# A change to a kernel

A Trainium2 kernel in raw Bass. Each change is traced through the code before it is run; then its result is given, and at the end why.

## The inputs

The reference program's inputs, by name, type and shape:

~~~text
x: float32 [32, 112, 512]
ctx_2048: float32 [32, 375, 512]
mask_Bx1xSxS2_ff0: float32 [32, 1, 112, 375]
L0_xattn_Wq: float32 [512, 512]
L0_xattn_bq: float32 [512]
L0_xattn_Wk: float32 [512, 128]
L0_xattn_bk: float32 [128]
L0_xattn_Wv: float32 [512, 128]
L0_xattn_bv: float32 [128]
L0_xattn_Wo: float32 [512, 512]
L0_xattn_bo: float32 [512]
L0_xattn_gamma: float32 [512]
L0_xattn_beta: float32 [512]
L1_xattn_Wq: float32 [512, 512]
L1_xattn_bq: float32 [512]
L1_xattn_Wk: float32 [512, 128]
L1_xattn_bk: float32 [128]
L1_xattn_Wv: float32 [512, 128]
L1_xattn_bv: float32 [128]
L1_xattn_Wo: float32 [512, 512]
L1_xattn_bo: float32 [512]
L1_xattn_gamma: float32 [512]
L1_xattn_beta: float32 [512]
~~~

## The kernel

This version passes the check below. Parts that the changes do not touch are left out, as marked.

~~~python
import concourse.bass as bass
from concourse import mybir
from contextlib import ExitStack
F32 = mybir.dt.float32
BF16 = mybir.dt.bfloat16
U32 = mybir.dt.uint32
I32 = mybir.dt.int32
ALU = mybir.AluOpType
ACT = mybir.ActivationFunctionType
AX_X = mybir.AxisListType.X
B, S, S2, D = 32, 112, 375, 512
NH, NKV, HD = 32, 8, 16
NG = NH // NKV
LAYERS = 2
PAR = 2
P = 128
DC = D // P
KC = 3
KCS = S2 // KC
GL = NG * S
SCALE = float(HD) ** -0.5
EPS = 1e-6
LOWEST = -3.0e38
UNITS = LAYERS * B // PAR
PER = B // PAR
TERMS = [(0, 0), (0, 1), (1, 0), (1, 1), (0, 2), (2, 0)]
NT = len(TERMS)
KT = NT * HD
PARTS = 3
KM = KT + PARTS
MLOADS = 4
MROW = B * S * S2 // (MLOADS * KCS)
BLOADS = 4
BROW = B * S * S2 // (BLOADS * P)
assert MROW * MLOADS * KCS == B * S * S2 == BROW * BLOADS * P
PIECES = 12
HALF = PIECES // 2
PAIRS = NH // 2
PAIRS_AT = [2, 1, 2, 2, 0, 1, 1, 1, 2, 2, 1, 1]
PAIR0 = [sum(PAIRS_AT[:k]) for k in range(PIECES + 1)]
HH = NH // 2
NSTACK = 2 * NT
assert KCS * KC == S2 and PAIR0[-1] == PAIRS and KM <= P and PAIR0[7] >= PAIRS // 2
def units(p, i):
    main = i
    ahead = i + p
    post = i - 1 + p
    proj = i + 1
    stored = i - 1
    return main, ahead, post, proj, stored
def exists(p, i):
    return tuple(0 <= n < UNITS for n in units(p, i))
def layers(p, i):
    return tuple(0 if n < PER else 1 for n in units(p, i))
def starts_layer(p, i):
    return isinstance(i, int) and (p, i) == (0, PER - 1)
def need(eng, sem, value):
    if isinstance(value, int) and value <= 0:
        return
    eng.wait_ge(sem, value)
def piece(k):
    half, chunk, pair = k // HALF, (k % HALF) // 2, k % 2
    return chunk, [4 * half + 2 * pair + j for j in range(2)]
def cross_attention_two_layers(nc, xT_d, x_d, ctxT_d, mask_d, mflat_d, W, out):
    y_d = nc.dram_tensor("y_mid", (B, S, D), F32, kind="Internal").ap()
    yT_d = nc.dram_tensor("yT_mid", (B, P, DC * S), F32, kind="Internal").ap()
    mbits_d = mflat_d.rearrange("n p m -> (n p m)").rearrange("(n p m) -> n p m", n=BLOADS, p=P)
    with ExitStack() as ctx:
        def sb(name, shape, dt=F32):
            return ctx.enter_context(nc.sbuf_tensor(name, shape, dt))
        def ps(name, shape, dt=F32):
            return ctx.enter_context(nc.psum_tensor(name, shape, dt))
        def sem(name):
            return ctx.enter_context(nc.semaphore(name))
        def two(make, name, *a):
            return [make(f"{name}{n}", *a) for n in range(2)]
        wq = two(sb, "wq", [P, DC, NG, P])
        wk = two(sb, "wk", [P, DC, P])
# ... lines 79 to 82 left out
        bk = two(sb, "bk", [P, 1])
# ... lines 84 to 87 left out
        ident = sb("ident", [P, P])
        ident4 = sb("ident4", [S, NG, S])
        negident = sb("negident", [S, S], BF16)
# ... lines 91 to 95 left out
        mcol = sb("mcol", [P, 1])
        mrow = sb("mrow", [1, 2])
        mflag = sb("mflag", [1, 1], I32)
        ctxT = two(sb, "ctxT", [P, DC, S2])
        xT = two(sb, "xT", [P, DC, S])
        xin = two(sb, "xin", [S, D])
        mask = two(sb, "mask", [S, S2])
        qf = sb("qf", [P, GL])
        qr = sb("qr", [P, GL])
        qp = sb("qp", [P, PARTS, GL], BF16)
        kf = sb("kf", [P, S2])
        kr = sb("kr", [P, S2])
        kp = two(sb, "kp", [P, PARTS, S2], BF16)
        qs = two(sb, "qs", [P, NKV, GL], BF16)
        ks = two(sb, "ks", [P, NKV, S2], BF16)
        vs = two(sb, "vs", [KCS, KC, NKV, HD, 2])
        scratch = sb("scratch", [S, 2, S2])
        mx = two(sb, "mx", [S, NH])
        mr = sb("mr", [S, HH])
        mp = sb("mp", [S, PARTS, HH], BF16)
        mT = sb("mT", [PARTS * HH, S], BF16)
        probs = sb("probs", [P, PIECES, 2, GL])
        mbits = probs[:, :, :, :].rearrange("p a b c -> p (a b c)").bitcast(U32)
        oraw = [sb(f"oraw{h}", [P, GL]) for h in range(2)]
        oc = sb("oc", [P, GL])
        osum = sb("osum", [P, GL])
        orec = sb("orec", [P, GL])
        on = sb("on", [P, GL])
        res = sb("res", [S, D])
        tsum = sb("tsum", [S, D])
# ... lines 126 to 131 left out
        yT = sb("yT", [P, DC, S])
        sc = ps("sc", [P, 2, 512])
        ms = [ps(f"ms{h}", [P, 2, 512]) for h in range(2)]
        pv = ps("pv", [P, 512])
        job = ps("job", [P, 512])
# ... lines 137 to 141 left out
        ids = sem("ids")
        idd = sem("idd")
        warm_set = sem("warm_set")
        flag_col = sem("flag_col")
        flag_row = sem("flag_row")
        flag_ok = sem("flag_ok")
# ... lines 148 to 155 left out
        t_ps = two(sem, "t_ps")
        mt_ps = two(sem, "mt_ps")
        k_evac = two(sem, "k_evac")
# ... lines 159 to 168 left out
        yT_ready = two(sem, "yT_ready")
# ... lines 170 to 179 left out
        pv_evac = [two(sem, f"pv_evac{p}") for p in range(2)]
# ... lines 181 to 191 left out
        yT_out = two(sem, "yT_out")
        NK, NQ, NW = 2, 2, (6, 10)
        block = ctx.enter_context(nc.Block())
        @block.sync
        def _(sp):
            def count(value):
                return value if isinstance(value, int) else sp.snap(value)
            def batch(p, n, layer):
                return count(2 * n + p - B * layer)
            def load_ctx(p, n, layer):
                b, before = batch(p, n, layer), count(n)
                need(sp, v_ps[p], before)
                need(sp, k_ps[p], before)
                sp.dma_start(ctxT[p][:, :, :].rearrange("p a b -> p (a b)"), ctxT_d[b]).then_inc(ctx_in[p], 16)
            def load_mask(p, n, layer):
                b, before = batch(p, n, layer), count(PIECES * n)
                need(sp, sc_ps[p], before)
                sp.dma_start(mask[p][:, :], mask_d[b]).then_inc(mask_in[p], 16)
            def load_xT(p, n, layer):
                b, before = batch(p, n, layer), count(n)
                turned = count(16 * (n - PER) + 16) if layer == 1 else 0
                need(sp, q_ps[p], before)
                need(sp, yT_out[p], turned)
                src = xT_d if layer == 0 else yT_d
                sp.dma_start(xT[p][:, :, :].rearrange("p a b -> p (a b)"), src[b]).then_inc(xT_in[p], 16)
            def load_x(p, n, layer):
                b, before, half = batch(p, n, layer), count(n), count(PIECES * n + HALF)
                stored = count(16 * (n - PER) + 16) if layer == 1 else 0
                sp.wait_ge(sc_ps[p], half)
                need(sp, res_ready[p], before)
                need(sp, y_out[p], stored)
                src = x_d if layer == 0 else y_d
                sp.dma_start(xin[p][:, :], src[b]).then_inc(x_in[p], 16)
            def store_y(p, n, layer):
                b, made = batch(p, n, layer), count(n + 1)
                sp.wait_ge(y_ready[p], made)
                dst = y_d if layer == 0 else out
                sp.dma_start(dst[b], y[p][:, :]).then_inc(y_out[p], 16)
            def store_yT(p, n):
                b, made = batch(p, n, 0), count(n + 1)
                sp.wait_ge(yT_ready[p], made)
                sp.dma_start(yT_d[b], yT[:, :, :].rearrange("p a b -> p (a b)")).then_inc(yT_out[p], 16)
            def stack_terms(p, h, dst, src, which, of=range(PARTS)):
                for t, parts in enumerate(TERMS):
                    if parts[which] not in of:
                        continue
                    sp.dma_start(dst[HD * t:HD * t + HD, 4 * h:4 * h + 4, :].rearrange("d g n -> d (g n)"),
                                 src[64 * h:64 * h + 64, parts[which], :]).then_inc(stack[p][h], 16)
            def max_rows(p, h, value):
                sp.wait_ge(mt_evac[p], value)
                sp.dma_start(qs[p][KT:KM, 4 * h:4 * h + 4, :].rearrange("p g n -> p (g n)"), mT[:, :])\
                  .then_inc(m_rows[p][h], 16)
            def outputs(p, h, value):
                sp.wait_ge(pv_evac[p][h], value)
                sp.dma_start(osum[64 * h:64 * h + 64, :], oraw[h][1::2, :]).then_inc(sum_in[p], 16)
                sp.dma_start(oc[64 * h:64 * h + 64, :], oraw[h][0::2, :]).then_inc(o_in[p], 16)
            def slot(p, i, has, lay):
                main, ahead, post, proj, stored = units(p, i)
                m_ok, a_ok, p_ok, j_ok, s_ok = has
# ... lines 251 to 298 left out
            def load_rows(L):
                for dst, key in ((bv, "bv"), (bo, "bo"), (gamma, "gamma"), (beta, "beta")):
                    n = dst[L].shape[0]
                    sp.dma_start(dst[L][:, :], W[L][key].to_broadcast([n, dst[L].shape[1]])).then_inc(w_in[L], 16)
            def load_wk(L, landed):
                sp.dma_start(wk[L][:, :, :].rearrange("p a b -> p (a b)"), W[L]["Wk"]).then_inc(landed, 16)
                sp.dma_start(bk[L][:, :], W[L]["bk"]).then_inc(landed, 16)
            def load_wq(L, landed):
                sp.dma_start(wq[L][:, :, :, :].rearrange("p a b c -> p (a b c)"), W[L]["Wq"]).then_inc(landed, 16)
                sp.dma_start(bq[L][:, :], W[L]["bq"]).then_inc(landed, 16)
            def load_wvo(L):
                sp.dma_start(wv[L][:, :, :].rearrange("p a b -> p (a b)"), W[L]["Wv"]).then_inc(w_in[L], 16)
                sp.dma_start(wo[L][:, :, :].rearrange("p a b -> p (a b)"), W[L]["Wo"]).then_inc(w_in[L], 16)
# ... lines 312 to 323 left out
            for p in range(PAR):
                sp.wait_ge(y_out[p], 16 * UNITS)
        @block.gpsimd
        def _(pool):
            nc.gpsimd.memset(ident[:, :], 0.0).then_inc(ids, 1)
            nc.gpsimd.memset(ident4[:, :, :], 0.0).then_inc(ids, 1)
            nc.gpsimd.memset(negident[:, :], 0.0).then_inc(ids, 1)
            nc.gpsimd.memset(zero[:, :], 0.0).then_inc(ids, 1)
            nc.gpsimd.memset(neghalf[:, :], -0.5).then_inc(ids, 1)
            pool.wait_ge(ids, 5)
            nc.gpsimd.affine_select(out=ident[:, :], in_=ident[:, :], compare_op=ALU.not_equal, fill=1.0,
                                    base=0, pattern=[[-1, P]], channel_multiplier=1).then_inc(idd, 1)
            nc.gpsimd.affine_select(out=ident4[:, :, :], in_=ident4[:, :, :], compare_op=ALU.not_equal, fill=1.0,
                                    base=0, pattern=[[0, NG], [-1, S]], channel_multiplier=1).then_inc(idd, 1)
            nc.gpsimd.affine_select(out=negident[:, :], in_=negident[:, :], compare_op=ALU.not_equal, fill=-1.0,
                                    base=0, pattern=[[-1, S]], channel_multiplier=1).then_inc(idd, 1)
            def slot(p, i, has, lay):
                main, ahead, post, proj, stored = units(p, i)
                m_ok, a_ok, p_ok, j_ok, s_ok = has
                o = 1 - p
                if starts_layer(p, i):
                    pool.wait_ge(w_in[1], 16 * NW[1])
                def max_parts(u, h, n, before):
                    cols = mx[u][:, HH * h:HH * h + HH]
                    done = 4 * (2 * n + h)
                    pool.wait_ge(max_done[u], PAIRS * n + PAIRS // 2 * (h + 1))
                    if before is not None:
                        pool.wait_ge(mt_ps[before[0]], before[1])
                    nc.gpsimd.tensor_tensor(mp[:, 0, :], cols, zero[:, :].to_broadcast([S, HH]), ALU.add).then_inc(m_part[u], 1)
                    pool.wait_ge(m_part[u], done + 1)
                    nc.gpsimd.tensor_tensor(mr[:, :], cols, mp[:, 0, :], ALU.subtract).then_inc(m_part[u], 1)
                    pool.wait_ge(m_part[u], done + 2)
                    nc.gpsimd.tensor_tensor(mp[:, 1, :], mr[:, :], zero[:, :].to_broadcast([S, HH]), ALU.add).then_inc(m_part[u], 1)
                    pool.wait_ge(m_part[u], done + 3)
                    nc.gpsimd.tensor_tensor(mp[:, 2, :], mr[:, :], mp[:, 1, :], ALU.subtract)\
                      .then_inc(m_part[u], 1)
                def weighted(h):
                    cols = slice(GL // 2 * h, GL // 2 * (h + 1))
                    if h == 0:
                        pool.wait_ge(o_in[o], 32 * (post + 1))
                    pool.wait_ge(o_rec[o], 4 * post + 2 * h + 2)
                    nc.gpsimd.tensor_tensor(on[:, cols], oc[:, cols], orec[:, cols], ALU.mult).then_inc(on_ready[o], 1)
                if m_ok:
                    max_parts(p, 1, main, (p, 2 * main + 1))
                if s_ok:
                    pool.wait_ge(ln[p], 3 * (stored + 1))
                    nc.gpsimd.tensor_tensor(rstd[:, :], veps[:, :], neghalf[:, :], ALU.pow).then_inc(rs_ready[p], 1)
                if p_ok:
                    pool.wait_ge(x_in[o], 16 * (post + 1))
                    if s_ok:
                        pool.wait_ge(o_evac[p], stored + 1)
                    nc.gpsimd.tensor_tensor(res[:, :], xin[o][:, :], bo[lay[2]][:, :], ALU.add).then_inc(res_ready[o], 1)
                if j_ok:
                    pool.wait_ge(k_p1[p], proj + 1)
                    nc.gpsimd.tensor_tensor(kr[:, :], kf[:, :], kp[p][:, 0, :], ALU.subtract).then_inc(k_r[p], 1)
                    pool.wait_ge(k_p2[p], proj + 1)
                    nc.gpsimd.tensor_tensor(kp[p][:, 2, :], kr[:, :], kp[p][:, 1, :], ALU.subtract).then_inc(k_p3[p], 1)
                if p_ok:
                    weighted(0)
                if a_ok:
                    max_parts(o, 0, ahead, (p, 2 * main + 2) if m_ok else None)
                if j_ok:
                    for h in range(2):
                        cols = slice(GL // 2 * h, GL // 2 * (h + 1))
                        pool.wait_ge(q_p1[p], 2 * proj + h + 1)
                        nc.gpsimd.tensor_tensor(qr[:, cols], qf[:, cols], qp[:, 0, cols], ALU.subtract)\
                          .then_inc(q_r[p], 1)
                if p_ok:
                    weighted(1)
                if j_ok:
                    for h in range(2):
                        cols = slice(GL // 2 * h, GL // 2 * (h + 1))
                        pool.wait_ge(q_p2[p], 2 * proj + h + 1)
                        nc.gpsimd.tensor_tensor(qp[:, 2, cols], qr[:, cols], qp[:, 1, cols], ALU.subtract)\
                          .then_inc(q_p3[p], 1)
            pool.wait_ge(w_in[0], 16 * NW[0])
            run(pool, slot)
        @block.scalar
        def _(act):
            def slot(p, i, has, lay):
# ... lines 404 to 406 left out
                if starts_layer(p, i):
                    act.wait_ge(w_in[1], 16 * NW[1])
                    act.wait_ge(consts, 3)
                def exp(k):
                    if not m_ok:
                        return
                    act.wait_ge(sc_ps[p], PIECES * main + k + 1)
                    if k == 0 and p_ok:
                        act.wait_ge(pv_ps[o], 2 * post + 1)
                    if k == HALF and p_ok:
                        act.wait_ge(pv_ps[o], 2 * post + 2)
                    nc.scalar.activation(probs[0:KCS, k, :, :], sc[0:KCS, :, 0:GL], ACT.Exp)\
                      .then_inc(exp_done[p], 1)
                def pv_out(u, h, n, before):
                    act.wait_ge(pv_ps[u], 2 * n + h + 1)
                    if before is not None:
                        need(act, sum_in[1 - u], 32 * before)
                        need(act, o_in[1 - u], 32 * before)
                    nc.scalar.copy(oraw[h][:, :], pv[:, 0:GL]).then_inc(pv_evac[u][h], 1)
                def m_out(u, h, n, before):
                    act.wait_ge(mt_ps[u], 2 * n + h + 1)
                    if before is not None:
                        need(act, m_rows[before[0]][1 - h], 16 * before[1])
                    nc.scalar.copy(mT[:, :], job[0:PARTS * HH, 0:S]).then_inc(mt_evac[u], 1)
                for k in range(PIECES):
                    exp(k)
                    if k == 0 and p_ok:
                        pv_out(o, 1, post, post + o)
                    if k == 4 and j_ok:
                        act.wait_ge(k_ps[p], proj + 1)
                        if a_ok:
                            act.wait_ge(k_r[o], ahead + 1)
                        if m_ok:
                            act.wait_ge(stack[p][0], 16 * NSTACK * (main + 1))
                            act.wait_ge(stack[p][1], 16 * NSTACK * (main + 1))
                        nc.scalar.activation(kf[:, :], job[:, 0:S2], ACT.Identity, bias=bk[lay[3]][:, 0:1])\
                          .then_inc(k_evac[p], 1)
                        act.wait_ge(k_evac[p], proj + 1)
                        nc.scalar.copy(kp[p][:, 0, :], kf[:, :]).then_inc(k_p1[p], 1)
                    if k == 3 and m_ok:
                        m_out(p, 1, main, (p, main + 1))
                    if k == 5 and j_ok:
                        act.wait_ge(k_r[p], proj + 1)
                        nc.scalar.copy(kp[p][:, 1, :], kr[:, :]).then_inc(k_p2[p], 1)
                    if k == 6 and j_ok:
                        act.wait_ge(q_ps[p], proj + 1)
                        if a_ok:
                            act.wait_ge(q_r[o], 2 * (ahead + 1))
                            act.wait_ge(stack[o][0], 16 * NSTACK * (ahead + 1))
                            act.wait_ge(stack[o][1], 16 * NSTACK * (ahead + 1))
                        for c in range(NG):
                            nc.scalar.activation(qf[:, S * c:S * c + S], job[:, S * c:S * c + S], ACT.Identity,
                                                 bias=bqs[lay[3]][:, c:c + 1], scale=SCALE).then_inc(q_evac[p], 1)
                        for h in range(2):
                            cols = slice(GL // 2 * h, GL // 2 * (h + 1))
                            act.wait_ge(q_evac[p], NG * proj + 2 * h + 2)
                            nc.scalar.copy(qp[:, 0, cols], qf[:, cols]).then_inc(q_p1[p], 1)
                    if k == 7 and m_ok:
                        pv_out(p, 0, main, main + p if p_ok else None)
                    if k == 7 and s_ok and lay[4] == 0:
                        act.wait_ge(t_ps[p], stored + 1)
                        if not isinstance(stored, int) or 2 * stored + p > 0:
                            need(act, yT_out[o], 16 * (stored + p))
                        nc.scalar.copy(yT[:, :, :].rearrange("p a b -> p (a b)"), job[:, 0:GL])\
                          .then_inc(yT_ready[p], 1)
                    if k == 8 and a_ok:
                        m_out(o, 0, ahead, (p, main + 1) if m_ok else None)
                    if k == 8 and j_ok:
                        for h in range(2):
                            cols = slice(GL // 2 * h, GL // 2 * (h + 1))
                            act.wait_ge(q_r[p], 2 * proj + h + 1)
                            nc.scalar.copy(qp[:, 1, cols], qr[:, cols]).then_inc(q_p2[p], 1)
            act.wait_ge(warm_set, 1)
            nc.scalar.activation(warm[:, :], warm[:, :], ACT.Exp)
            act.wait_ge(w_k, 16 * NK)
            act.wait_ge(consts, 2)
            run(act, slot)
        @block.vector
        def _(dve):
            nc.vector.memset(warm[:, :], 0.0).then_inc(warm_set, 1)
            for p in range(PAR):
                nc.vector.memset(qs[p][:, :, :].bitcast(U32), 0)
                nc.vector.memset(ks[p][:, :, :], 1.0)
                last = nc.vector.memset(vs[p][:, :, :, :, 1], 1.0)
            last.then_inc(consts, 1)
            dve.wait_ge(w_q, 16 * NQ)
            nc.vector.tensor_scalar(bqs[0][:, :], bq[0][:, :], SCALE, None, ALU.mult).then_inc(consts, 1)
            for n in range(BLOADS):
                dve.wait_ge(mf_in[n], 16)
                nc.vector.tensor_reduce(mcols[:, n:n + 1], mbits[:, BROW * n:BROW * (n + 1)], AX_X, ALU.max).then_inc(flag_col, 1)
            dve.wait_ge(flag_col, BLOADS)
            nc.vector.tensor_reduce(mcol[:, :], mcols[:, :], AX_X, ALU.max).then_inc(flag_col, 1)
            dve.wait_ge(flag_row, 1)
            nc.vector.tensor_reduce(mrow[:, 0:1], pv[0:1, 0:P], AX_X, ALU.max).then_inc(flag_ok, 1)
            dve.wait_ge(flag_ok, 1)
            nc.vector.tensor_scalar(mflag[:, :], mrow[:, 0:1], 0.0, None, ALU.is_gt).then_inc(flag_ok, 1)
            dve.wait_ge(w_in[0], 16 * NW[0])
            def slots(masked):
                def slot(p, i, has, lay):
                    main, ahead, post, proj, stored = units(p, i)
                    m_ok, a_ok, p_ok, j_ok, s_ok = has
                    o = 1 - p
                    if starts_layer(p, i + 1):
                        dve.wait_ge(w_in[1], 16 * NW[1])
                        nc.vector.tensor_scalar(bqs[1][:, :], bq[1][:, :], SCALE, None, ALU.mult).then_inc(consts, 1)
                    def maximum(j):
                        dve.wait_ge(ms_ps[o], PAIRS * ahead + j + 1)
                        if masked:
                            nc.vector.tensor_tensor(scratch[:, :, :], ms[j % 2][0:S, :, 0:S2],
                                                    mask[o][:, :].unsqueeze(1).to_broadcast([S, 2, S2]), ALU.add)\
                              .then_inc(m_masked[o], 1)
                            dve.wait_ge(m_masked[o], PAIRS * ahead + j + 1)
                            nc.vector.tensor_reduce(mx[o][:, 2 * j:2 * j + 2], scratch[:, :, :], AX_X, ALU.max)\
                              .then_inc(max_done[o], 1)
                            dve.wait_ge(max_done[o], PAIRS * ahead + j + 1)
                        else:
                            nc.vector.tensor_reduce(mx[o][:, 2 * j:2 * j + 2], ms[j % 2][0:S, :, 0:S2], AX_X, ALU.max)\
                              .then_inc(max_done[o], 1)
                    def values():
                        dve.wait_ge(v_ps[o], ahead + 1)
                        if p_ok:
                            dve.wait_ge(pv_ps[o], 2 * (post + 1))
                        nc.vector.tensor_tensor(
                            vs[o][:, :, :, :, 0], job[0:KCS, 0:KC * P].rearrange("p (c g d) -> p c g d", c=KC, d=HD),
                            bv[lay[1]][:, :].rearrange("p (g d) -> p g d", d=HD).unsqueeze(1)
                            .to_broadcast([KCS, KC, NKV, HD]), ALU.add).then_inc(v_ready[o], 1)
                    def reciprocal(n):
                        if n == 0:
                            dve.wait_ge(sum_in[o], 32 * (post + 1))
                        nc.vector.reciprocal(orec[:, S * n:S * n + S], osum[:, S * n:S * n + S])\
                          .then_inc(o_rec[o], 1)
                    def residual():
                        dve.wait_ge(o_ps[p], stored + 1)
                        dve.wait_ge(res_ready[p], stored + 1)
                        nc.vector.tensor_tensor(tsum[:, :], job[0:S, 0:D], res[:, :], ALU.add)\
                          .then_inc(o_evac[p], 1)
                    def statistics():
                        dve.wait_ge(o_evac[p], stored + 1)
                        nc.vector.bn_stats(stats[:, :], tsum[:, :]).then_inc(ln[p], 1)
                    def deviation():
                        dve.wait_ge(ln[p], 3 * stored + 1)
                        nc.vector.memset(pause[:, :], 0.0)
                        nc.vector.bn_aggr(mv[:, :], stats[:, :]).then_inc(ln[p], 1)
                        dve.wait_ge(ln[p], 3 * stored + 2)
                        nc.vector.tensor_scalar(veps[:, :], mv[:, 1:2], EPS, None, ALU.add).then_inc(ln[p], 1)
                    def centred():
                        nc.vector.scalar_tensor_tensor(out=zg[:, :], in0=tsum[:, :], scalar=mv[:, 0:1], in1=gamma[lay[4]][:, :],
                                                       op0=ALU.subtract, op1=ALU.mult).then_inc(zg_ready[p], 1)
                    def result_rows():
                        dve.wait_ge(rs_ready[p], stored + 1)
                        dve.wait_ge(zg_ready[p], stored + 1)
                        need(dve, y_out[p], 16 * stored)
                        if not isinstance(stored, int) or 0 < stored <= PER:
                            need(dve, t_ps[p], stored if lay[4] == 0 else PER)
                        nc.vector.scalar_tensor_tensor(out=y[p][:, :], in0=zg[:, :], scalar=rstd[:, 0:1], in1=beta[lay[4]][:, :],
                                                       op0=ALU.mult, op1=ALU.add).then_inc(y_ready[p], 1)
                    for k in range(PIECES):
                        if k == 0 and a_ok and masked:
                            dve.wait_ge(mask_in[o], 16 * (ahead + 1))
                        if k == 7 and a_ok and not masked:
                            dve.wait_ge(mask_in[o], 16 * (ahead + 1))
                        for step in range(max(PAIRS_AT[k], 1)):
                            if a_ok and step < PAIRS_AT[k]:
                                maximum(PAIR0[k] + step)
                            if k == 0 and step == 0 and s_ok:
                                residual()
                            if k == 1 and s_ok:
                                statistics()
                                deviation()
                            if k == 2 and step == 0 and a_ok:
                                values()
                            if k == 2 and step == 1 and s_ok:
                                centred()
                            if k == 3 and step == 0 and s_ok:
                                result_rows()
                            if k == 4 and p_ok:
                                reciprocal(0)
                            if k == 5 and p_ok:
                                reciprocal(1)
                            if k == 6 and p_ok:
                                reciprocal(2)
                            if k == 7 and p_ok:
                                reciprocal(3)
                return slot
            dve.wait_ge(flag_ok, 2)
            any_mask = dve.value_load(mflag[0:1, 0:1], min_val=0, max_val=1)
            with dve.If(any_mask == 0):
# ... lines 594 to 597 left out
        def _(pe):
            def slots(masked):
                def slot(p, i, has, lay):
# ... lines 601 to 603 left out
                    if starts_layer(p, i):
                        pe.wait_ge(w_in[1], 16 * NW[1])
                    job_free = [(o_evac[p], stored + 1) if s_ok else (mt_evac[p], 2 * main + 1) if m_ok else None]
                    def take_job_bank():
                        if job_free[0] is not None:
                            pe.wait_ge(*job_free[0])
                    def scores(k):
                        chunk, groups = piece(k)
                        if k == 0 or k == HALF:
                            pe.wait_ge(m_rows[p][k // HALF], 16 * (main + 1))
                        if k > 0:
                            pe.wait_ge(exp_done[p], PIECES * main + k)
                        elif p_ok:
                            pe.wait_ge(exp_done[o], PIECES * (post + 1))
                        rows = slice(KCS * chunk, KCS * chunk + KCS)
                        for j, g in enumerate(groups):
                            last = nc.tensor.matmul(sc[0:KCS, j, 0:GL], ks[p][0:KM, g, rows], qs[p][0:KM, g, :],
                                                    start=True, stop=not masked)
                            if masked:
                                last = nc.tensor.matmul(sc[0:KCS, j, 0:GL], mask[p][:, rows],
                                                        ident4[:, :, :].rearrange("p c l -> p (c l)"),
                                                        start=False, stop=True)
                        last.then_inc(sc_ps[p], 1)
                    def maximum(j):
                        if j % (PAIRS // 2) == 0:
                            pe.wait_ge(stack[o][2 * j // PAIRS], 16 * NSTACK * (ahead + 1))
                        if j >= 2:
                            pe.wait_ge(max_done[o], PAIRS * ahead + j - 1)
                        elif m_ok:
                            pe.wait_ge(max_done[p], PAIRS * main + PAIRS - 1 + j)
                        for n in range(2):
                            g, c = (2 * j + n) // NG, (2 * j + n) % NG
                            last = nc.tensor.matmul(ms[j % 2][0:S, n, 0:S2], qs[o][0:KT, g, S * c:S * c + S], ks[o][0:KT, g, :],
                                                    start=True, stop=True)
                        last.then_inc(ms_ps[o], 1)
                    def values(u, h, n, before):
                        if h == 0:
                            pe.wait_ge(v_ready[u], n + 1)
                        if before is not None:
                            need(pe, pv_evac[before[0]][1 - h], before[1])
                        for chunk in range(KC):
                            pe.wait_ge(exp_done[u], PIECES * n + HALF * h + 2 * chunk + 2)
                            for j in range(4):
                                last = nc.tensor.matmul(pv[32 * j:32 * j + 32, 0:GL],
                                                        vs[u][:, chunk, 4 * h + j, :, :].rearrange("s d two -> s (d two)"),
                                                        probs[0:KCS, HALF * h + 2 * chunk + j // 2, j % 2, :],
                                                        start=(chunk == 0), stop=(chunk == KC - 1))
                        last.then_inc(pv_ps[u], 1)
                    def max_columns(u, h, n):
                        take_job_bank()
                        pe.wait_ge(m_part[u], 4 * (2 * n + h + 1))
                        nc.tensor.matmul(job[0:PARTS * HH, 0:S], mp[:, :, :].rearrange("p a b -> p (a b)"), negident[:, :],
                                         start=True, stop=True).then_inc(mt_ps[u], 1)
                        job_free[0] = (mt_evac[u], 2 * n + h + 1)
                    def project_values(chunks):
                        if 0 in chunks:
                            take_job_bank()
                        for c in chunks:
                            for t in range(DC):
                                last = nc.tensor.matmul(job[0:KCS, P * c:P * c + P], ctxT[o][:, t, KCS * c:KCS * c + KCS],
                                                        wv[lay[1]][:, t, :], start=(t == 0), stop=(t == DC - 1))
                        if KC - 1 in chunks:
                            last.then_inc(v_ps[o], 1)
                            job_free[0] = (v_ready[o], ahead + 1)
                    def project_keys(chunks):
                        if 0 in chunks:
                            take_job_bank()
                            pe.wait_ge(ctx_in[p], 16 * (proj + 1))
                        for t in chunks:
                            last = nc.tensor.matmul(job[:, 0:S2], wk[lay[3]][:, t, :], ctxT[p][:, t, :],
                                                    start=(t == 0), stop=(t == DC - 1))
                        if DC - 1 in chunks:
                            last.then_inc(k_ps[p], 1)
                            job_free[0] = (k_evac[p], proj + 1)
                    def project_outputs(heads):
                        if 0 in heads:
                            take_job_bank()
                            pe.wait_ge(on_ready[o], 2 * post + 1)
                        if 2 in heads:
                            pe.wait_ge(on_ready[o], 2 * post + 2)
                        for c in heads:
                            last = nc.tensor.matmul(job[0:S, 0:D], on[:, S * c:S * c + S], wo[lay[2]][:, c, :],
                                                    start=(c == 0), stop=(c == NG - 1))
                        if NG - 1 in heads:
                            last.then_inc(o_ps[o], 1)
                            job_free[0] = (o_evac[o], post + 1)
                    def transpose_rows():
                        take_job_bank()
                        pe.wait_ge(y_ready[p], stored + 1)
                        for t in range(DC):
                            last = nc.tensor.transpose(job[:, S * t:S * t + S], y[p][:, P * t:P * t + P], ident[0:S, 0:S])
                        last.then_inc(t_ps[p], 1)
                        job_free[0] = (yT_ready[p], stored + 1)
                    def project_queries(heads):
                        if 0 in heads:
                            take_job_bank()
                            pe.wait_ge(xT_in[p], 16 * (proj + 1))
                        for c in heads:
                            for t in range(DC):
                                last = nc.tensor.matmul(job[:, S * c:S * c + S], wq[lay[3]][:, t, c, :], xT[p][:, t, :],
                                                        start=(t == 0), stop=(t == DC - 1))
                        if NG - 1 in heads:
                            last.then_inc(q_ps[p], 1)
                            job_free[0] = (q_evac[p], NG * (proj + 1))
                    for k in range(PIECES):
                        pairs = iter(range(PAIR0[k], PAIR0[k + 1]) if a_ok else ())
                        def next_maximum():
                            for j in [j for _, j in zip(range(1), pairs)]:
                                maximum(j)
                        if m_ok:
                            scores(k)
                        next_maximum()
                        if k == 0 and p_ok:
                            values(o, 1, post, (o, post + 1))
                        if k == 1 and a_ok:
                            project_values((0, 1))
                        if k == 2 and a_ok:
                            project_values((2,))
                        if k == 3 and m_ok:
                            max_columns(p, 1, main)
                        if k == 4 and j_ok:
                            project_keys((1, 2, 3))
                        if k == 5 and j_ok:
                            project_queries((0, 1))
                        if k == 6 and j_ok:
                            project_queries((2, 3))
                        if k == 7 and m_ok:
                            values(p, 0, main, (o, post + 1) if p_ok else None)
                        if k == 7 and s_ok and lay[4] == 0:
                            transpose_rows()
                        if k == 8 and a_ok:
                            max_columns(o, 0, ahead)
                        if k == 9 and p_ok:
                            project_outputs((0,))
                        if k == 10 and p_ok:
                            project_outputs((1, 2))
                        if k == 11 and p_ok:
                            project_outputs((3,))
                        next_maximum()
                        if k == 3 and j_ok:
                            project_keys((0,))
                return slot
            pe.wait_ge(idd, 3)
            pe.wait_ge(w_k, 16 * NK)
            pe.wait_ge(w_q, 16 * NQ)
            slots(False)(*FIRST, exists(*FIRST), layers(*FIRST))
            pe.wait_ge(idd, 3)
            pe.wait_ge(flag_col, BLOADS + 1)
            nc.tensor.transpose(pv[0:1, 0:P], mcol[:, :], ident[:, :]).then_inc(flag_row, 1)
            pe.wait_ge(w_in[0], 16 * NW[0])
            pe.wait_ge(flag_ok, 2)
            any_mask = pe.value_load(mflag[0:1, 0:1], min_val=0, max_val=1)
            with pe.If(any_mask == 0):
                run(pe, slots(False), after=FIRST)
            with pe.Else():
                run(pe, slots(True), after=FIRST)
FIRST = (0, -1)
def run(eng, slot, after=None):
    def at(i):
        for p in range(PAR):
            if (p, i) != after:
                slot(p, i, exists(p, i), layers(p, i))
    def loop(first, end, layer):
        with eng.Fori(first, end) as i:
            for p in range(PAR):
                slot(p, i, (True,) * 5, (layer,) * 5)
# ... lines 770 to 777 left out
def kernel(**inputs):
# ... lines 779 to 783 left out
    def put(name, a):
        a = np.ascontiguousarray(a)
        arrays["in_" + name] = a
        return nc.dram_tensor("in_" + name, a.shape, mybir.dt.from_np(a.dtype), kind="ExternalInput").ap()
# ... lines 788 to 795 left out
    W = []
# ... lines 797 to 811 left out
    out = nc.dram_tensor("out", (B, S, D), F32, kind="ExternalOutput").ap()
# ... lines 813 to 816 left out
~~~

## The check

Each version is built for the chip and then run in the instruction-level simulator with its race detector on. The run must end, and the outputs must be finite and agree with the reference within bounds. A version can fail by a data race, a semaphore race, a deadlock, NaN or inf, wrong values, a read of memory that it has not written, or a refusal by the build. The simulator fills memory that was never written with NaN and refuses most reads of bytes that still belong to an earlier tile.

## Change 1, to the kernel above

~~~diff
--- before.py
+++ after.py
@@ -112,7 +112,8 @@
         scratch = sb("scratch", [S, 2, S2])
         mx = two(sb, "mx", [S, NH])
         mr = sb("mr", [S, HH])
-        mp = sb("mp", [S, PARTS, HH], BF16)
+        mwide = sb("mwide", [S, P], BF16)
+        mp = mwide[:, 0:PARTS * HH].rearrange("p (a b) -> p a b", a=PARTS)
         mT = sb("mT", [PARTS * HH, S], BF16)
         probs = sb("probs", [P, PIECES, 2, GL])
         mbits = probs[:, :, :, :].rearrange("p a b c -> p (a b c)").bitcast(U32)
@@ -330,7 +331,8 @@
             nc.gpsimd.memset(negident[:, :], 0.0).then_inc(ids, 1)
             nc.gpsimd.memset(zero[:, :], 0.0).then_inc(ids, 1)
             nc.gpsimd.memset(neghalf[:, :], -0.5).then_inc(ids, 1)
-            pool.wait_ge(ids, 5)
+            nc.gpsimd.memset(mwide[:, :], 0.0).then_inc(ids, 1)
+            pool.wait_ge(ids, 6)
             nc.gpsimd.affine_select(out=ident[:, :], in_=ident[:, :], compare_op=ALU.not_equal, fill=1.0,
                                     base=0, pattern=[[-1, P]], channel_multiplier=1).then_inc(idd, 1)
             nc.gpsimd.affine_select(out=ident4[:, :, :], in_=ident4[:, :, :], compare_op=ALU.not_equal, fill=1.0,
@@ -439,7 +441,7 @@
                         if m_ok:
                             act.wait_ge(stack[p][0], 16 * NSTACK * (main + 1))
                             act.wait_ge(stack[p][1], 16 * NSTACK * (main + 1))
-                        nc.scalar.activation(kf[:, :], job[:, 0:S2], ACT.Identity, bias=bk[lay[3]][:, 0:1])\
+                        nc.scalar.activation(kf[:, :], pv[:, 0:S2], ACT.Identity, bias=bk[lay[3]][:, 0:1])\
                           .then_inc(k_evac[p], 1)
                         act.wait_ge(k_evac[p], proj + 1)
                         nc.scalar.copy(kp[p][:, 0, :], kf[:, :]).then_inc(k_p1[p], 1)
@@ -448,6 +450,12 @@
                     if k == 5 and j_ok:
                         act.wait_ge(k_r[p], proj + 1)
                         nc.scalar.copy(kp[p][:, 1, :], kr[:, :]).then_inc(k_p2[p], 1)
+                    if k == 6 and s_ok and lay[4] == 0:
+                        act.wait_ge(t_ps[p], stored + 1)
+                        if not isinstance(stored, int) or 2 * stored + p > 0:
+                            need(act, yT_out[o], 16 * (stored + p))
+                        nc.scalar.copy(yT[:, :, :].rearrange("p a b -> p (a b)"), pv[:, 0:GL])\
+                          .then_inc(yT_ready[p], 1)
                     if k == 6 and j_ok:
                         act.wait_ge(q_ps[p], proj + 1)
                         if a_ok:
@@ -463,13 +471,7 @@
                             nc.scalar.copy(qp[:, 0, cols], qf[:, cols]).then_inc(q_p1[p], 1)
                     if k == 7 and m_ok:
                         pv_out(p, 0, main, main + p if p_ok else None)
-                    if k == 7 and s_ok and lay[4] == 0:
-                        act.wait_ge(t_ps[p], stored + 1)
-                        if not isinstance(stored, int) or 2 * stored + p > 0:
-                            need(act, yT_out[o], 16 * (stored + p))
-                        nc.scalar.copy(yT[:, :, :].rearrange("p a b -> p (a b)"), job[:, 0:GL])\
-                          .then_inc(yT_ready[p], 1)
-                    if k == 8 and a_ok:
+                    if k == 7 and a_ok:
                         m_out(o, 0, ahead, (p, main + 1) if m_ok else None)
                     if k == 8 and j_ok:
                         for h in range(2):
@@ -570,7 +572,6 @@
                                 maximum(PAIR0[k] + step)
                             if k == 0 and step == 0 and s_ok:
                                 residual()
-                            if k == 1 and s_ok:
                                 statistics()
                                 deviation()
                             if k == 2 and step == 0 and a_ok:
@@ -636,11 +637,17 @@
                             last = nc.tensor.matmul(ms[j % 2][0:S, n, 0:S2], qs[o][0:KT, g, S * c:S * c + S], ks[o][0:KT, g, :],
                                                     start=True, stop=True)
                         last.then_inc(ms_ps[o], 1)
-                    def values(u, h, n, before):
-                        if h == 0:
+                    def values(u, h, n):
+                        if h == 1:
+                            pe.wait_ge(pv_evac[u][0], n + 1)
+                        else:
                             pe.wait_ge(v_ready[u], n + 1)
-                        if before is not None:
-                            need(pe, pv_evac[before[0]][1 - h], before[1])
+                            if s_ok and lay[4] == 0:
+                                pe.wait_ge(yT_ready[p], stored + 1)
+                            elif j_ok:
+                                pe.wait_ge(k_evac[p], proj + 1)
+                            elif p_ok:
+                                pe.wait_ge(pv_evac[o][1], post + 1)
                         for chunk in range(KC):
                             pe.wait_ge(exp_done[u], PIECES * n + HALF * h + 2 * chunk + 2)
                             for j in range(4):
@@ -652,7 +659,7 @@
                     def max_columns(u, h, n):
                         take_job_bank()
                         pe.wait_ge(m_part[u], 4 * (2 * n + h + 1))
-                        nc.tensor.matmul(job[0:PARTS * HH, 0:S], mp[:, :, :].rearrange("p a b -> p (a b)"), negident[:, :],
+                        nc.tensor.matmul(job[:, 0:S], mwide[:, :], negident[:, :],
                                          start=True, stop=True).then_inc(mt_ps[u], 1)
                         job_free[0] = (mt_evac[u], 2 * n + h + 1)
                     def project_values(chunks):
@@ -667,14 +674,14 @@
                             job_free[0] = (v_ready[o], ahead + 1)
                     def project_keys(chunks):
                         if 0 in chunks:
-                            take_job_bank()
+                            if p_ok:
+                                pe.wait_ge(pv_evac[o][1], post + 1)
                             pe.wait_ge(ctx_in[p], 16 * (proj + 1))
                         for t in chunks:
-                            last = nc.tensor.matmul(job[:, 0:S2], wk[lay[3]][:, t, :], ctxT[p][:, t, :],
+                            last = nc.tensor.matmul(pv[:, 0:S2], wk[lay[3]][:, t, :], ctxT[p][:, t, :],
                                                     start=(t == 0), stop=(t == DC - 1))
                         if DC - 1 in chunks:
                             last.then_inc(k_ps[p], 1)
-                            job_free[0] = (k_evac[p], proj + 1)
                     def project_outputs(heads):
                         if 0 in heads:
                             take_job_bank()
@@ -688,12 +695,14 @@
                             last.then_inc(o_ps[o], 1)
                             job_free[0] = (o_evac[o], post + 1)
                     def transpose_rows():
-                        take_job_bank()
+                        if j_ok:
+                            pe.wait_ge(k_evac[p], proj + 1)
+                        elif p_ok:
+                            pe.wait_ge(pv_evac[o][1], post + 1)
                         pe.wait_ge(y_ready[p], stored + 1)
                         for t in range(DC):
-                            last = nc.tensor.transpose(job[:, S * t:S * t + S], y[p][:, P * t:P * t + P], ident[0:S, 0:S])
+                            last = nc.tensor.transpose(pv[:, S * t:S * t + S], y[p][:, P * t:P * t + P], ident[0:S, 0:S])
                         last.then_inc(t_ps[p], 1)
-                        job_free[0] = (yT_ready[p], stored + 1)
                     def project_queries(heads):
                         if 0 in heads:
                             take_job_bank()
@@ -714,7 +723,7 @@
                             scores(k)
                         next_maximum()
                         if k == 0 and p_ok:
-                            values(o, 1, post, (o, post + 1))
+                            values(o, 1, post)
                         if k == 1 and a_ok:
                             project_values((0, 1))
                         if k == 2 and a_ok:
@@ -725,20 +734,16 @@
                             project_keys((1, 2, 3))
                         if k == 5 and j_ok:
                             project_queries((0, 1))
+                        if k == 6 and s_ok and lay[4] == 0:
+                            transpose_rows()
                         if k == 6 and j_ok:
                             project_queries((2, 3))
                         if k == 7 and m_ok:
-                            values(p, 0, main, (o, post + 1) if p_ok else None)
-                        if k == 7 and s_ok and lay[4] == 0:
-                            transpose_rows()
-                        if k == 8 and a_ok:
+                            values(p, 0, main)
+                        if k == 7 and a_ok:
                             max_columns(o, 0, ahead)
-                        if k == 9 and p_ok:
-                            project_outputs((0,))
-                        if k == 10 and p_ok:
-                            project_outputs((1, 2))
-                        if k == 11 and p_ok:
-                            project_outputs((3,))
+                        if k >= 8 and p_ok:
+                            project_outputs((k - 8,))
                         next_maximum()
                         if k == 3 and j_ok:
                             project_keys((0,))
~~~

### Trace

1. The diff in order.
- `mp` becomes a view of `mwide` [112, 128] BF16, columns 0 to 47.
- Pool adds a memset of `mwide`, and its wait on `ids` goes from 5 to 6.
- ACT reads keys from `pv` instead of `job`.
- The `yT` copy moves to k=6 and reads `pv`; `m_out(o, 0, ...)` moves to k=7.
- DVE runs `statistics` and `deviation` at k=0 after `residual`.
- PE `values` gets new waits, and `max_columns` writes `job[:, 0:S]` from all of `mwide`.
- `project_keys` and `transpose_rows` write `pv`, drop `take_job_bank()` and no longer set `job_free`.
- Transposes move to k=6, `max_columns(o, 0, ahead)` to k=7, and output projections to k=8..11.

2. `mwide`. Columns 48..127 are written only by the memset. Six memsets increment `ids`, and Pool waits for 6 before the `affine_select`s that raise `idd`; PE waits `idd` 3. Pool's `m_part` writes also follow that wait. The view splits 48 columns as 3 × 16, so `mp[:, 2, :]` is columns 32..47. The matmul has K=112, M=128, N=112: legal, and 448 bytes of one bank. ACT reads rows 0..47 only; the added rows are finite zeros. SBUF grows by 160 bytes per partition. This closes.

3. DVE at k=0: `residual` increments `o_evac`, `statistics` waits for it, and `deviation` waits on its own `ln` counts 3·stored+1 and +2. All three run at step 0 only, so the counts still rise by 3 per unit. `centred` at k=2 still follows `veps`. No wait there needs a later DVE instruction.

4. `job` without keys and transposes. In a middle slot the users are `project_values` (k=1,2), `max_columns(p,1)` (k=3), `project_queries` (k=5,6), `max_columns(o,0)` (k=7) and outputs (k=8..11). Each first use calls `take_job_bank()`, and `job_free` becomes v_ready, mt_evac 2·main+2, q_evac, mt_evac 2·ahead+1, o_evac. The tuple `(k - 8,)` gives heads 0, 1, 2, 3; head 0 waits on `on_ready` 2·post+1 and head 2 on 2·post+2. The chain is whole.

5. Does a middle slot deadlock at k=6 or k=7? PE issues scores(6), transposes after `k_evac` (ACT k=4) and `y_ready` (DVE k=3), then the last queries. ACT performs exp(6), the `yT` copy, then the query evacuation. PE scores(7) needs exp(6), already ahead of those. `values(p, 0, main)` needs `yT_ready` and exp pieces 0..5, all earlier on ACT. `max_columns(o, 0, ahead)` needs 8 maxima; `PAIR0[7]` is 9, so they were issued by k=6. ACT reaches `pv_out(p,0)` and then `m_out(o,0)` in the same order as PE. SP's slot body is left out, but the printed engines show no cycle.

6. `pv` in a middle slot. `values(o,1,post)` waits `pv_evac[o][0]`, from the previous slot's k=7. Keys wait `pv_evac[o][1]`. Transposes wait `k_evac[p]`, and `values(p,0)` waits `yT_ready`. When no transpose exists the fallback is `k_evac`, which follows keys, which follow `pv_evac[o][1]`. At i=31, j_ok is false and lay[4] is 1, so `pv_evac[o][1]` is awaited directly. These uses are serial.

7. The first slots. FIRST is (0, -1): units are main -1, ahead -1, post -2, proj 0, stored -2, so only j_ok holds. PE does `project_keys((0,))`, then `(1, 2, 3)`, in `pv[:, 0:375]`, raising `k_ps[0]` to 1; p_ok is false, so no bank wait. ACT then runs `nc.scalar.activation(kf[:, :], pv[:, 0:S2], ...)` after `k_ps[0]` 1 and raises `k_evac[0]`.

8. What does PE do next? `project_queries((0, 1))` calls `take_job_bank()` with `job_free[0]` None: s_ok and m_ok are false and keys no longer set it. The old key assignment made PE wait `k_evac[0]` 1 here; that wait has gone. PE's other wait is `xT_in[0]` 16.

9. After FIRST, PE runs `pe.wait_ge(idd, 3)`, `pe.wait_ge(flag_col, BLOADS + 1)` and `nc.tensor.transpose(pv[0:1, 0:P], mcol[:, :], ident[:, :])`. This writes partition 0, columns 0..127 of `pv`, inside the bytes ACT reads for unit 0's keys. Does `flag_col` 5 imply ACT's read? DVE raises it after `w_q`, `mf_in[n]` and its own reductions; none needs ACT or `k_evac`. `idd` comes from Pool before its slots. `xT_in[0]` for unit 0 is a load with `before` 0, which needs no ACT result. ACT itself waits `w_k` and `consts` 2 before starting, so it can be late.

10. The only possible cover is in the partly omitted SP lines, if the `mf_in` loads were issued behind something that needs ACT; nothing printed shows that. In the old code `pv` was not used by FIRST, so the flag transpose was free there. The Trainium skill says the engines synchronise only through semaphores, and that TensorE and ScalarE touching one PSUM bank and quadrant together is a collision. DVE's subsequent `mrow` read of `pv[0:1, 0:P]` is likewise not ordered against ACT's read of the same bank and quadrant.

11. Does slot (1, -1) add another? `maximum(0)` at k=0 waits `stack[0][0]` for unit 0, whose source `kp` comes from `kf`, so PE's keys at k=3 follow ACT's read of `pv`. PE also waited `flag_ok` 2, after DVE's `mrow` read. Closed there; the window is only the flag transpose.

12. Weighing: the steady-state bank chain and the zero-padded stationary operand hold. The start-up transpose of the mask flag overwrites key sums in `pv` with no wait on `k_evac[0]`. A detector would be expected to see an unordered TensorE write against a ScalarE read on partition 0 of one bank. Corrupted keys are possible too, but depend on timing and come after the race. The forecast is a data race.

Verdict before the run: it fails with a data race (chance of passing: 7 in 100).

### Result

The version failed with a data race.

~~~text
PsumBankConflict: PSUM bank conflict (core 0): PE WRITE(pv) and the earlier Activation READ(pv) both use PSUM bank 6, partitions 0-31, and nothing orders them: the earlier instruction is Activation instruction #2 and engine PE is only synchronized with Activation instructions through #0.
Prior Instruction I-2295 : ACT Activation wait:S[k_ps0]>=1 out=[dt.float32@kf_set:[[375, 128], [1, 375]]] in=[dt.float32@pv_set:[[512, 128], [1, 375]], dt.float32@bk0_set:[[1, 128], [1, 1]], 1, 0] func=ActivationFunctionType.Identity  update:S[k_evac0]++1
Current Instruction I-7449 :  PE Matmult wait:S[flag_col]>=5 out=[dt.float32@pv_set:[[512, 1], [1, 128]]] in=[dt.float32@ident_set:[[128, 128], [1, 128]], dt.float32@mcol_set:[[1, 128], [1, 1]]] start_tensor_calc=True stop_tensor_calc=True is_transpose=True tile_size=(128, 32) tile_position=(0, 0)  update:S[flag_row]++1
~~~

## Trying a fix

Step 9 already found this fault. PE I-7449, waiting `flag_col` >= 5, writes partition 0 of `pv` in bank 6. ACT I-2295 reads `pv` after `k_ps0` and raises `k_evac0`. A PE wait on `k_evac[0]` 1 must precede the transpose; it also orders DVE's `mrow` read through `flag_row`.

~~~diff
--- before.py
+++ after.py
@@ -755,4 +755,5 @@
             pe.wait_ge(idd, 3)
             pe.wait_ge(flag_col, BLOADS + 1)
+            pe.wait_ge(k_evac[0], 1)
             nc.tensor.transpose(pv[0:1, 0:P], mcol[:, :], ident[:, :]).then_inc(flag_row, 1)
             pe.wait_ge(w_in[0], 16 * NW[0])
~~~

The count 1 marks ACT's whole read of unit 0's keys. That read needs only `k_ps[0]`, `w_k`, `warm_set` and `consts` 2, none of which needs the flag, so no cycle is visible. The second increment of `k_evac[0]` follows PE's keys of a later slot, hence the wait. Later `pv` and `job` uses appear ordered. The remaining risk is a second fault at a layer edge or in the left-out SP order, now that transposes and maxima move earlier. A pass is likely. Chance of passing: 87 in 100.

The patched version passed the check.

The run confirms that the added wait cures the fault and that the rest of change 1 passes in the simulator; the patched version was not run on a chip. It gives up the overlap of the flag transpose, and of what follows it on PE, with ACT's read of unit 0's key sums. "must precede the transpose" is too strong: sending the transpose and DVE's read to `sc`, idle in FIRST, would also separate them. "needs only" passes over ACT's left-out lines, and "none of which needs the flag" rests also on SP's left-out lines, which issue the loads; the patched run ended, so no cycle runs through either.

## Why change 1 failed

Before the change the keys went to `job`, so `pv` was unused in FIRST and the flag transpose needed no wait for ACT. The rule comes from the message and from the Trainium skill's page on PSUM: two engines on one bank and quadrant collide, without arbitration. On a chip, accesses that overlap in time could raise the collision error and give wrong data (not run); a transpose finishing before the read would also replace key sums on partition 0.

The trace in hindsight. The forecast was right, with the cause reached. Steps 7 to 9 decided it.

Step 10 rightly looks to the partly omitted SP lines for cover, but is too narrow in "if the `mf_in` loads were issued behind something that needs ACT": cover could equally have come through the `xT_in[0]` load, also issued there, of which step 9 says without proof that it "needs no ACT result". The result settles that neither gave it. Step 10's DVE read of `pv` into `mrow` as a second unordered pair follows from the code, but the message does not report it; in the patched version it follows ACT's read through PE's wait and `flag_row`.

Step 5 rested on SP's left-out slot body. The patched version, which keeps that `pv` schedule, supports the closings in steps 5 and 6 in the simulator only.

To carry over. When a change moves work into another PSUM bank, list every user of that bank, start-up code outside the loop included, and check that a removed bank-free record was not the only wait that ordered the next writer.
